# A change to a kernel

A Trainium2 kernel in raw Bass. Each change is traced through the code before it is run; then its result is given, and at the end why.

## The inputs

From the reference program:

~~~python
kernel_name = 'mk_seq_postln_d4_jaxref_r8_2ce64b'
~~~

The reference program's inputs, by name, type and shape:

~~~text
L0_attn_query: float32 [1, 2048, 128]
L0_attn_Wq: float32 [128, 128]
L0_attn_bq: float32 [128]
L0_attn_Wk: float32 [128, 128]
L0_attn_bk: float32 [128]
L0_attn_Wv: float32 [128, 128]
L0_attn_bv: float32 [128]
L0_attn_Wo: float32 [128, 128]
L0_attn_bo: float32 [128]
L0_ffn_router_w: float32 [8, 128]
L0_ffn_router_b: float32 [8]
L0_ffn_w1: float32 [8, 1024, 128]
L0_ffn_b1: float32 [8, 1024]
L0_ffn_w2: float32 [8, 128, 512]
L0_ffn_b2: float32 [8, 128]
L1_attn_Wq: float32 [128, 128]
L1_attn_bq: float32 [128]
L1_attn_Wk: float32 [128, 128]
L1_attn_bk: float32 [128]
L1_attn_Wv: float32 [128, 128]
L1_attn_bv: float32 [128]
L1_attn_Wo: float32 [128, 128]
L1_attn_bo: float32 [128]
L1_attn_decay_param: float32 []
L1_ffn_w1_w: float32 [512, 128]
L1_ffn_w1_s: float32 [512]
L1_ffn_w2_w: float32 [512, 128]
L1_ffn_w2_s: float32 [512]
L1_ffn_h1_w: float32 [512, 512]
L1_ffn_h1_s: float32 [512]
L1_ffn_h2_w: float32 [512, 512]
L1_ffn_h2_s: float32 [512]
L1_ffn_w3_w: float32 [128, 512]
L1_ffn_w3_s: float32 [128]
L2_attn_W_in: float32 [128, 256]
L2_attn_conv_x_w: float32 [4, 1, 128]
L2_attn_conv_x_b: float32 [128]
L2_attn_conv_z_w: float32 [4, 1, 128]
L2_attn_conv_z_b: float32 [128]
L2_attn_W_xdbl: float32 [128, 96]
L2_attn_W_dt: float32 [64, 128]
L2_attn_inv_dt: float32 [128]
L2_attn_D: float32 [128]
L2_attn_W_out: float32 [256, 128]
L2_attn_b_out: float32 [128]
L2_ffn_wqkv: float32 [2, 128, 1536]
L2_ffn_q_scale: float32 [2, 64]
L2_ffn_k_scale: float32 [2, 64]
L2_ffn_wo: float32 [2, 512, 128]
L2_ffn_ln_g: float32 [2, 128]
L2_ffn_ln_b: float32 [2, 128]
L2_ffn_w1: float32 [2, 128, 682]
L2_ffn_b1: float32 [2, 682]
L2_ffn_w2: float32 [2, 341, 128]
L2_ffn_b2: float32 [2, 128]
L3_attn_scaling: float32 [64]
L3_attn_qkv_w: float32 [1536, 128]
L3_attn_qkv_b: float32 [1536]
L3_attn_o_w: float32 [128, 1024]
L3_attn_o_b: float32 [128]
L3_ffn_w1_w: float32 [512, 128]
L3_ffn_w1_s: float32 [512]
L3_ffn_w2_w: float32 [512, 128]
L3_ffn_w2_s: float32 [512]
L3_ffn_h1_w: float32 [512, 512]
L3_ffn_h1_s: float32 [512]
L3_ffn_h2_w: float32 [512, 512]
L3_ffn_h2_s: float32 [512]
L3_ffn_w3_w: float32 [128, 512]
L3_ffn_w3_s: float32 [128]
~~~

## The kernel

This version passes the check below. Parts that the changes do not touch are left out, as marked.

~~~python
from contextlib import ExitStack
import numpy as np
import concourse.bass as bass
from concourse import mybir
F32 = mybir.dt.float32
BF16 = mybir.dt.bfloat16
F16 = mybir.dt.float16
I32 = mybir.dt.int32
U32 = mybir.dt.uint32
ALU = mybir.AluOpType
ACT = mybir.ActivationFunctionType
AX = mybir.AxisListType
T, P, NT, NB = 2048, 128, 16, 4
# ... lines 14 to 16 left out
SPEC = [
    ("ident", 128), ("bmask", 128), ("hmask", 16), ("sin", 16), ("cos", 16), ("ones", 128),
    ("b0", 384), ("bo0", 128), ("rb", 8), ("iota8", 8), ("mb1", 64), ("mb2", 8),
# ... lines 20 to 38 left out
        self.sem, self.base = sem, base
# ... lines 40 to 61 left out
        self.PS = ctx.enter_context(nc.psum_tensor("PS", [P, 8, 512], F32))
# ... lines 63 to 65 left out
    def counter(self, name, n):
        if name not in self.sems:
            if self.retired:
                self.sems[name], self.raised[name] = self.retired.pop()
            else:
                self.sems[name], self.raised[name] = self.ctx.enter_context(self.nc.semaphore("s_" + name)), 0
        base = self.raised[name]
        self.raised[name] = base + n
        return Signal(self.sems[name], base)
# ... lines 75 to 77 left out
    def c(self, name, a=0, b=None, p0=0, p1=P):
        o, w = OFF[name]
        return self.CB[p0:p1, o + a:o + (w if b is None else b)]
# ... lines 81 to 86 left out
    def bank(self, b, n=512, p0=0, p1=P):
# ... lines 88 to 96 left out
class Loads:
# ... lines 98 to 119 left out
    def sp_taps(self, e, after_l1):
        e.wait_ge(*after_l1.end(4))
        e.dma_start(self.k.W2[:, 0:1024], self.k.A["cw"].broadcast_to([P, 1024])).then_inc(self.cw.sem, 16)
# ... lines 123 to 138 left out
class Transpose:
# ... lines 140 to 159 left out
    def act(self, e):
        k = self.k
        for b in (1, 3):
            e.wait_ge(*self.done(b + 1))
            e.activation(k.XT[:, b * 512:(b + 1) * 512], k.bank(self.banks[1]), ACT.Copy).then_inc(self.odd.sem)
# ... lines 165 to 169 left out
class ShiftedTranspose:
# ... lines 171 to 178 left out
    def pe(self, e):
        k = self.k
        for b in range(NB):
            if self.rows:
                self.rows(e, b)
            if b >= 2:
                self.ready(e, b - 2)
            for j in range(4):
                i = e.transpose(k.PS[:, b % 2, j * 128:(j + 1) * 128], k.X[:, 4 * b + j, :], k.eye)
            i.then_inc(self.done.sem)
    def act(self, e):
        k = self.k
        for b in range(NB):
            e.wait_ge(*self.done(b + 1))
            e.activation(k.XT[64:128, b * 512 + 1:(b + 1) * 512 + 1], k.bank(b % 2, p0=64), ACT.Copy).then_inc(self.upper.sem)
    def dve(self, e):
        k = self.k
        for b in range(NB):
            e.wait_ge(*self.done(b + 1))
            e.tensor_copy(k.XT[0:64, b * 512:(b + 1) * 512], k.bank(b % 2, p1=64)).then_inc(self.lower.sem)
def rsqrt(k, e, o, v, n, slot, step, at):
    a, b = k.NR[:, 0, slot:slot + n], k.NR[:, 1, slot:slot + n]
    e.wait_ge(*step(at))
    e.tensor_single_scalar(a.bitcast(I32), v.bitcast(I32), 1, ALU.logical_shift_right).then_inc(step.sem)
    e.wait_ge(*step(at + 1))
    e.tensor_scalar(o.bitcast(I32), a.bitcast(I32), -1.0, 1597463007.0, ALU.mult, ALU.add).then_inc(step.sem)
    for r in range(3):
        e.wait_ge(*step(at + 2 + 3 * r))
        e.tensor_tensor(a, o, o, ALU.mult).then_inc(step.sem)
        e.wait_ge(*step(at + 3 + 3 * r))
        e.scalar_tensor_tensor(out=b, in0=a, scalar=-0.5, in1=v, op0=ALU.mult, op1=ALU.mult).then_inc(step.sem)
        e.wait_ge(*step(at + 4 + 3 * r))
        e.scalar_tensor_tensor(out=o, in0=b, scalar=1.5, in1=o, op0=ALU.add, op1=ALU.mult).then_inc(step.sem)
    return at + 11
class LayerNorm:
    STEPS = 13
    def __init__(self, k):
        self.k = k
        self.added = k.counter("ln_added", NB)
        self.stats = k.counter("ln_stats", 8 * NB)
        self.step = k.counter("ln_steps", self.STEPS)
        self.even = k.counter("x_even_rows", 8)
        self.odd = k.counter("x_odd_rows", 8)
    def rows(self, e, b):
        e.wait_ge(*self.even(2 * (b + 1)))
        e.wait_ge(*self.odd(2 * (b + 1)))
    def dve(self, e, b, src):
        self.dve_add(e, b, src)
        self.dve_stats(e, b)
    def dve_add(self, e, b, src):
        xs = self.k.X[:, 4 * b:4 * b + 4, :]
        e.tensor_tensor(xs, src, xs, ALU.add).then_inc(self.added.sem)
    def dve_stats(self, e, b, part=0, parts=1):
        k, n = self.k, 4 // parts
        xs = k.X[:, 4 * b:4 * b + 4, :]
        e.wait_ge(*self.added(b + 1))
        for j in range(n * part, n * part + n):
            e.bn_stats(k.ST[:, b, j, :], xs[:, j, :]).then_inc(self.stats.sem)
        e.wait_ge(*self.stats(8 * b + 2 * n * part + n))
        for j in range(n * part, n * part + n):
            e.bn_aggr(k.MV[:, b, j, :], k.ST[:, b, j, :]).then_inc(self.stats.sem)
    def dve_scale(self, e):
        k = self.k
        var, rs, off = self.scales()
        e.wait_ge(*self.stats(8 * NB))
        e.tensor_scalar(four4(var), k.MV[:, :, :, 1], 1e-5, None, ALU.add).then_inc(self.step.sem)
        at = rsqrt(k, e, rs, var, 16, 0, self.step, 1)
        e.wait_ge(*self.step(at))
        e.scalar_tensor_tensor(out=four4(off), in0=k.MV[:, :, :, 0], scalar=-1.0, in1=four4(rs), op0=ALU.mult, op1=ALU.mult).then_inc(self.step.sem)
        for t in range(0, NT, 2):
            e.tensor_scalar(k.X[:, t, :], k.X[:, t, :], k.MV[:, t // 4, t % 4, 0:1], rs[:, t:t + 1], ALU.subtract, ALU.mult).then_inc(self.even.sem)
    def act_scale(self, e):
        k = self.k
        var, rs, off = self.scales()
        e.wait_ge(*self.step(self.STEPS))
        for t in range(1, NT, 2):
            e.activation(k.X[:, t, :], k.X[:, t, :], ACT.Identity, scale=rs[:, t:t + 1], bias=off[:, t:t + 1]).then_inc(self.odd.sem)
    def scales(self):
        nr = self.k.NR
        return nr[:, 2, 0:16], nr[:, 2, 16:32], nr[:, 2, 32:48]
# ... lines 259 to 265 stand in the diff
        wk = k.wk
        self.wqkv, self.wo = k.W2[:, 0:384], k.W2[:, 384:512]
        tiles = lambda ap: ap.rearrange("p (t f) -> p t f", t=NT)
        self.Q, self.K, self.V = tiles(wk(0, 2048)), tiles(wk(2048, 2048)), tiles(wk(4096, NT * 129))
        o = 4096 + NT * 129
        self.TMP = [wk(o + i * 512, 512) for i in range(2)]
        o += 1024
        self.K4 = [four(wk(o + i * 512, 512)) for i in range(2)]
        o += 1024
        self.R = four(wk(o, 576))
        o += 576
        self.QT, self.CQT = wk(o, 2048), wk(o + 2048, 2048)
        o += 4096
        self.NUM = [wk(o + i * 288, 288) for i in range(3)]
        o += 864
        self.AO = tiles(wk(o, 2048))
        o += 2048
        self.SM = [wk(o + i * 64, 64) for i in range(2)]
        self.AT = self.QT
        self.xt = Transpose(k, self.x_loaded)
# ... lines 286 to 305 stand in the diff
        self.out = k.counter("l0_out", 4)
        self.ln = LayerNorm(k)
    def x_loaded(self, e, b):
        if not b:
            e.wait_ge(*self.ld.cb(16))
            e.wait_ge(*self.ld.x(16))
    def pe(self, e):
        k, PS = self.k, self.k.PS
        self.xt.pe(e)
        e.wait_ge(*self.ld.w2(16))
        def project(t):
            if t % 4 == 0:
                self.xt.ready(e, t // 4)
# ... lines 319 to 325 stand in the diff
        e.wait_ge(*self.ones(1))
        for t in range(NT + 1):
            if t + 3 < NT:
                project(t + 3)
# ... lines 330 to 336 stand in the diff
        for b in range(NB):
            if b >= 2:
                e.wait_ge(*self.qt(b - 1))
            else:
                e.wait_ge(*self.norm(64))
# ... lines 342 to 348 stand in the diff
                e.wait_ge(*self.cqt(t // 4 + 1))
            for br, src in enumerate((self.QT, self.CQT)):
                n = 2 * t + br
                if n >= 4:
                    e.wait_ge(*self.cosine(n - 3))
                e.matmul(k.bank(2 + n % 4, 288), src[:, t * 128:(t + 1) * 128], self.R[:, 2 * br:2 * br + 2, :], start=True, stop=True).then_inc(self.num.sem)
        for b in range(NB):
            if b >= 2:
                e.wait_ge(*self.at(b - 1))
            for j in range(4):
                e.wait_ge(*self.ao(4 * b + j + 1))
                i = e.transpose(PS[:, b % 2, j * 128:(j + 1) * 128], self.AO[:, 4 * b + j, :], k.eye)
            i.then_inc(self.aotr.sem)
        for b in range(NB):
            e.wait_ge(*self.at(b + 1))
            if b >= 2:
                e.wait_ge(*self.ln.added(b - 1))
            for j in range(4):
                t = 4 * b + j
                i = e.matmul(PS[:, 6 + b % 2, j * 128:(j + 1) * 128], self.AT[:, t * 128:(t + 1) * 128], self.wo, start=True, stop=True)
            i.then_inc(self.out.sem)
    def act(self, e):
        k, PS, c = self.k, self.k.PS, self.k.c
        self.xt.act(e)
# ... lines 373 to 379 stand in the diff
                kb, sn, cs = self.K4[u % 2], c("sin", u, u + 1), c("cos", u, u + 1)
                if u >= 2:
                    e.wait_ge(*self.kv(u - 1))
                e.wait_ge(*self.norm(4 * u + self.KN))
                e.activation(kb[:, 0, :], self.K[:, u, :], ACT.Copy, scale=sn)
                e.activation(kb[:, 1, :], self.K[:, u, :], ACT.Copy, scale=cs)
                e.wait_ge(*self.comp(u + 1))
                e.activation(kb[:, 3, :], kb[:, 2, :], ACT.Copy, scale=cs)
                e.activation(kb[:, 2, :], kb[:, 2, :], ACT.Copy, scale=sn).then_inc(self.scaled.sem)
        for b in range(NB):
            e.wait_ge(*self.qtr(b + 1))
            e.activation(self.QT[:, b * 512:(b + 1) * 512], k.bank(b % 2), ACT.Copy).then_inc(self.qt.sem)
        for t in range(NT):
            nb = self.NUM[t % 3]
            if t >= 3:
                e.wait_ge(*self.ao(t - 2))
            for i in range(2):
                n = 2 * t + i
                e.wait_ge(*self.num(n + 1))
                e.activation(nb[:, 144 * i:144 * i + 144], PS[:, 2 + n % 4, 0:144], ACT.Copy, scale=c("sin", t, t + 1)).then_inc(self.sine.sem)
        for b in range(NB):
            e.wait_ge(*self.aotr(b + 1))
            e.activation(self.AT[:, b * 512:(b + 1) * 512], k.bank(b % 2), ACT.Copy).then_inc(self.at.sem)
    def dve(self, e):
        k, PS, c = self.k, self.k.PS, self.k.c
        self.xt.dve(e)
        for t in range(NT + 1):
            u = t - 1
            if t < NT:
                bk, sm = (2, 3, 0, 1)[t % 4], self.SM[t % 2]
                qk = self.TMP[t % 2][:, 0:256]
                g = qk.rearrange("p (g d) -> p g d", d=8)
                if t >= 2:
                    e.wait_ge(*self.norm(4 * (t - 2) + self.QN))
                e.wait_ge(*self.proj(t + 1))
                e.tensor_tensor(qk, PS[:, bk, 0:256], c("b0", 0, 256), ALU.add).then_inc(self.soft.sem)
            if t:
                sv, gv = self.SM[u % 2][:, 32:64], self.TMP[u % 2][:, 0:256].rearrange("p (g d) -> p g d", d=8)
# ... lines 418 to 442 stand in the diff
            e.tensor_scalar(self.CQT[:, s_], self.QT[:, s_], -1.0, 1.0, ALU.mult, ALU.add).then_inc(self.cqt.sem)
        for t in range(NT + 1):
            if t < NT:
                nb = self.NUM[t % 3]
                for i in range(2):
                    n, half = 2 * t + i, nb[:, 144 * i:144 * i + 144]
                    e.wait_ge(*self.sine(n + 1))
                    e.scalar_tensor_tensor(out=half, in0=PS[:, 2 + n % 4, 144:288], scalar=c("cos", t, t + 1), in1=half, op0=ALU.mult, op1=ALU.add).then_inc(self.cosine.sem)
# ... lines 451 to 463 stand in the diff
            e.wait_ge(*self.out(b + 1))
            self.ln.dve(e, b, four(PS[:, 6 + b % 2, :]))
    def pool(self, e):
        k, c = self.k, self.k.c
        e.memset(self.V[:, :, 128], 1.0).then_inc(self.ones.sem)
        self.xt.ready(e, 3)
        e.tensor_tensor(k.X[:, :, :], k.X[:, :, :], c("bo0").unsqueeze(1).broadcast_to([P, NT, P]), ALU.add).then_inc(self.biased.sem)
        for t in range(NT):
            if t >= 2:
                e.wait_ge(*self.kv(t - 1))
            e.wait_ge(*self.norm(4 * t + self.KN))
# ... lines 475 to 481 stand in the diff
        self.k, self.ld = k, ld
        wk = k.wk
        self.XH, self.XL = wk(0, 1024).bitcast(F16), wk(1024, 1024).bitcast(F16)
        self.WH = [wk(2048 + x * 1536, 768).bitcast(F16) for x in range(8)]
        self.WL = [wk(2816 + x * 1536, 768).bitcast(F16) for x in range(8)]
        self.G3 = wk(14336, 1024).bitcast(BF16)
        self.GS = [wk(15360 + i * 512, 512) for i in range(2)]
        self.S1 = [wk(16384 + i * 512, 512) for i in range(4)]
        self.HP = [wk(18432 + i * 512, 512).bitcast(F16).rearrange("p (s n) -> p s n", s=2) for i in range(4)]
        self.TM = wk(20480, 512)
        self.ACC = [k.XB[:, :, :].rearrange("p t f -> p (t f)"), wk(20992, 512)]
        self.MB1, self.MB2 = wk(21504, 64), wk(21568, 8)
        by = lambda ap, w=8: ap.rearrange("p (t e) -> p t e", e=w)
        self.GP = by(k.XT[:, 1024:1792], 48).bitcast(BF16)
        self.G, self.L = by(k.XT[:, 1792:1920]), by(k.XT[:, 1920:2048])
        self.M8, self.IX, self.IF, self.O1 = (by(k.W2[:, i * 128:(i + 1) * 128]) for i in range(4))
        self.RG, self.GW = by(self.ACC[0][:, 0:128]), by(self.ACC[0][:, 128:192], 16)
        self.router = k.W2[:, 512:520]
        self.before = before
        self.begin = Barrier(k)
        self.xtr = k.counter("moe_x_transposed", 4)
        self.xh = k.counter("moe_x_high", 4)
        self.xl = k.counter("moe_x_low", 4)
        self.wh = k.counter("moe_w_high", 64)
        self.wl = k.counter("moe_w_low", 64)
        self.bias = k.counter("moe_biases", 2)
        self.zero = k.counter("moe_gates_zero", 1)
        self.logit = k.counter("moe_logits", 1)
        self.top = k.counter("moe_top", 46)
        self.gexp = k.counter("moe_gate_exp", 1)
        self.gtr = k.counter("moe_gates_transposed", 4)
        self.gt = k.counter("moe_gt", 4)
        self.up = k.counter("moe_up", 256)
        self.gbc = k.counter("moe_gate_spread", 32)
        self.gs = k.counter("moe_gate_row", 32)
        self.silu = k.counter("moe_silu", 128)
        self.gated = k.counter("moe_gated", 32)
        self.hid = k.counter("moe_hidden", 128)
        self.hh = k.counter("moe_hidden_high", 128)
        self.hl = k.counter("moe_hidden_low", 128)
        self.down = k.counter("moe_down", 128)
        self.summed = k.counter("moe_summed", 28)
        self.otr = k.counter("moe_out_transposed", 4)
        self.ln = LayerNorm(k)
    AHEAD = 4
    @staticmethod
    def job(i):
        return i // 32, i // 4 % 8, i % 4
    def w_parts(self, x, part):
        W0 = self.k.W0
        for src, o, n in ((W0[:, x * 1024:(x + 1) * 1024], 0, 256), (W0[:, 8192 + x * 512:8192 + (x + 1) * 512], 1024, 128)):
            yield src[:, part * n:(part + 1) * n], slice(o + part * n, o + (part + 1) * n)
    def pe(self, e):
        k, PS = self.k, self.k.PS
        self.begin.meet(e)
        for b in range(NB):
            self.before.rows(e, b)
            if b >= 2:
                e.wait_ge(*self.xl(b - 1))
            for j in range(4):
                i = e.transpose(PS[:, b % 2, j * 128:(j + 1) * 128], k.X[:, 4 * b + j, :], k.eye)
            i.then_inc(self.xtr.sem)
        for t in range(NT):
            if t % 4 == 0:
                e.wait_ge(*self.xh(t // 4 + 1))
            i = e.matmul(PS[:, 7, t * 8:t * 8 + 8], k.XT[:, t * 128:(t + 1) * 128], self.router, start=True, stop=True)
        i.then_inc(self.logit.sem)
        def first(i):
            b, x, kb = self.job(i)
            s_ = slice(b * 512, (b + 1) * 512)
            if i < 32 and not kb:
                e.wait_ge(*self.wl(8 * x + 8))
            if not i:
                e.wait_ge(*self.xl(4))
            for half in range(2):
                bk, o = (i % 2, kb * 128) if not half else (2 + i % 3, 512 + kb * 128)
                if not half and i >= 2:
                    e.wait_ge(*self.silu(i - 1))
                if half and i >= 3:
                    e.wait_ge(*self.hid(i - 2))
                e.matmul(k.bank(bk), self.WH[x][:, o:o + 128], self.XH[:, s_], start=True, stop=False)
                e.matmul(k.bank(bk), self.WL[x][:, o:o + 128], self.XH[:, s_], start=False, stop=False)
                e.matmul(k.bank(bk), self.WH[x][:, o:o + 128], self.XL[:, s_], start=False, stop=True).then_inc(self.up.sem)
# ... lines 565 to 615 left out
        k, PS = self.k, self.k.PS
# ... lines 617 to 622 left out
    def act(self, e):
# ... lines 624 to 626 left out
        def w_high(x, part):
            if not part:
                e.wait_ge(*self.ld.moe[x](32))
            for src, q in self.w_parts(x, part):
                e.activation(self.WH[x][:, q], src, ACT.Copy, scale=64.0).then_inc(self.wh.sem)
# ... lines 632 to 634 left out
        for b in range(NB):
            s_ = slice(b * 512, (b + 1) * 512)
            e.wait_ge(*self.xtr(b + 1))
            e.activation(k.XT[:, s_], k.bank(b % 2), ACT.Copy)
            e.activation(self.XH[:, s_], k.bank(b % 2), ACT.Copy).then_inc(self.xh.sem)
# ... lines 640 to 643 left out
        for i in range(128 + 1):
# ... lines 645 to 658 left out
            if 1 <= i:
# ... lines 660 to 663 left out
                e.activation(self.HP[j % 4][:, 0, :], self.S1[j % 4], ACT.Copy, scale=0.125).then_inc(self.hh.sem)
# ... lines 665 to 667 left out
    def act_gates(self, e, b):
        e.wait_ge(*self.gtr(b + 1))
        e.activation(self.G3[0:96, b * 512:(b + 1) * 512], self.k.bank(5, p1=96), ACT.Copy).then_inc(self.gt.sem)
    def act_spread(self, e, n):
# ... lines 672 to 674 left out
        e.activation(self.GS[n % 2], self.k.bank(5), ACT.Copy, scale=1.0 / 64).then_inc(self.gs.sem)
    def dve(self, e):
        k, PS, c = self.k, self.k.PS, self.k.c
# ... lines 678 to 732 left out
    def gates(self, e):
        k, PS, c, top = self.k, self.k.PS, self.k.c, self.top
        tok = lambda ap, w=8: ap.unsqueeze(2).broadcast_to([P, NT, w])
        G, L, M8, IX, IF, O1, RG, GW, GP = self.G, self.L, self.M8, self.IX, self.IF, self.O1, self.RG, self.GW, self.GP
        e.wait_ge(*self.logit(1))
        e.tensor_tensor(L, PS[:, 7, 0:128].rearrange("p (t e) -> p t e", t=NT), c("rb").unsqueeze(1).broadcast_to([P, NT, 8]), ALU.add).then_inc(top.sem)
# ... lines 739 to 750 left out
        e.reciprocal(GW[:, 2, :], GW[:, 2, :]).then_inc(top.sem)
        e.wait_ge(*top(37))
        e.tensor_tensor(GW[:, 3, :], GW[:, 1, :], GW[:, 2, :], ALU.mult).then_inc(top.sem)
        iota = c("iota8").unsqueeze(1).broadcast_to([P, NT, 8])
        e.tensor_tensor(G, iota, IF[:, :, 0:1].broadcast_to([P, NT, 8]), ALU.is_equal)
        e.tensor_tensor(O1, iota, IF[:, :, 1:2].broadcast_to([P, NT, 8]), ALU.is_equal).then_inc(top.sem)
# ... lines 757 to 784 left out
class DecayAttention:
# ... lines 786 to 788 left out
    def __init__(self, k, ld, before):
# ... lines 790 to 794 left out
        self.K, self.V = tiles(wk(4096, 2048)), tiles(wk(6144, 2048))
# ... lines 796 to 801 left out
        self.before = before
# ... lines 803 to 807 left out
        self.proj = k.counter("l1_qk", 8)
# ... lines 809 to 822 left out
    def pe(self, e):
        k, PS, w = self.k, self.k.PS, self.w
        self.begin.meet(e)
        self.xt.pe(e)
        for b in range(NB):
            s_ = slice(b * 512, (b + 1) * 512)
            self.xt.ready(e, b)
            for h in range(2):
# ... lines 831 to 833 left out
                e.matmul(k.bank(2 + n % 4), w[:, h * 128:(h + 1) * 128], k.XT[:, s_], start=True, stop=True).then_inc(self.proj.sem)
        for p in range(9):
# ... lines 836 to 844 left out
            if p:
# ... lines 846 to 850 left out
                for j in range(2):
                    t = 2 * u + j
                    i = e.matmul(PS[:, u % 2, j * 128:(j + 1) * 128], self.K[:, t, :], self.V[:, t, :], start=True, stop=True)
                i.then_inc(self.prod.sem)
        for b in range(NB + 1):
# ... lines 856 to 864 left out
            if b:
# ... lines 866 to 868 left out
                for j in range(4):
# ... lines 870 to 873 left out
                    i = e.matmul(o_, self.V[:, t, :], self.PT[u % 2][:, j * 128:(j + 1) * 128], start=t == 0, stop=True)
# ... lines 875 to 885 left out
    def act(self, e):
# ... lines 887 to 909 left out
        for b in range(NB):
            e.wait_ge(*self.outs(b + 1))
            e.activation(self.OT[:, b * 512:(b + 1) * 512], k.bank(2 + b), ACT.Copy).then_inc(self.ot.sem)
    def dve(self, e):
        k, PS, c, SC = self.k, self.k.PS, self.k.c, self.SC
# ... lines 915 to 929 left out
        for b in range(NB):
            s_, tb, at = slice(b * 512, (b + 1) * 512), self.TM[b], 5 * b
            e.wait_ge(*self.proj(2 * b + 1))
# ... lines 933 to 936 left out
            e.tensor_tensor(self.QDT[:, s_].rearrange("p (c n) -> p c n", n=128), self.QT[:, s_].rearrange("p (c n) -> p c n", n=128),
                            self.DROW.unsqueeze(1).broadcast_to([P, 4, 128]), ALU.mult).then_inc(self.qk.sem)
            e.wait_ge(*self.proj(2 * b + 2))
# ... lines 940 to 946 left out
        for p in range(10):
            if p < 8:
# ... lines 949 to 955 left out
                e.tensor_tensor(two(tb[:, 0:256]), p4[:, :, 0, :], bias[:, 0:1, :].broadcast_to([P, 2, 128]), ALU.add).then_inc(self.kvs.sem)
                e.tensor_tensor(self.V[:, 2 * p:2 * p + 2, :], p4[:, :, 1, :], bias[:, 1:2, :].broadcast_to([P, 2, 128]), ALU.add).then_inc(self.kvs.sem)
# ... lines 958 to 981 left out
        for b in range(NB):
# ... lines 983 to 985 left out
            e.tensor_tensor(four(self.PT[b % 2]), four(k.bank(6 + b % 2)), self.DT.unsqueeze(1).broadcast_to([P, 4, 128]), ALU.mult).then_inc(self.prob.sem)
# ... lines 987 to 990 left out
    def pool(self, e):
# ... lines 992 to 994 left out
        e.tensor_tensor(k.X[:, :, :], k.X[:, :, :], k.c("l1bo").unsqueeze(1).broadcast_to([P, NT, P]), ALU.add).then_inc(self.biased.sem)
class Ternary:
    BY = [2.0 ** -7, 2.0 ** -14]
    def __init__(self, k, W, aux, loaded, f, before, banks=(0, 1)):
# ... lines 999 to 1013 left out
        self.before, self.xbanks = before, banks
# ... lines 1015 to 1038 left out
        k, PS = self.k, self.k.PS
# ... lines 1040 to 1086 left out
    def act(self, e):
# ... lines 1088 to 1090 left out
        for i in range(4):
            q = slice(i * 256, (i + 1) * 256)
            e.activation(self.WP[0][:, q], self.W[:, q], ACT.Copy).then_inc(self.wh.sem)
        self.before.act_scale(e)
        for b in range(NB):
            s_ = slice(b * 512, (b + 1) * 512)
            e.wait_ge(*self.xtr(b + 1))
            e.activation(self.XP[0][:, s_], k.bank(self.xbanks[b % 2]), ACT.Copy).then_inc(self.xh.sem)
        for n in range(17):
# ... lines 1100 to 1105 left out
            if n:
                m = n - 1
                e.wait_ge(*self.gated(m + 1))
                e.activation(self.HA[0][:, m % 4, m // 4 * 512:(m // 4 + 1) * 512], self.GT[m % 3], ACT.Copy).then_inc(self.high0.sem)
        for i in range(4):
            e.activation(self.HP[1][0][:, i, :], self.h[1][:, i, :], ACT.Copy).then_inc(self.hh1.sem)
        e.wait_ge(*self.scales(3))
        for n in range(33):
# ... lines 1114 to 1121 left out
            if 1 <= n <= 16:
                m = n - 1
                e.wait_ge(*self.gelu(n))
                e.activation(self.HB[0][:, m % 4, m // 4 * 512:(m // 4 + 1) * 512], self.S1[m % 3], ACT.Copy, scale=self.BY[1]).then_inc(self.high1.sem)
    def dve(self, e):
        k, PS, c, f = self.k, self.k.PS, self.k.c, self.f
# ... lines 1128 to 1156 left out
        for b in range(NB):
# ... lines 1158 to 1160 left out
            e.tensor_tensor(k.XB[:, :, :], four(PS[:, 2 + (b + 4) % 6, :]), c(f + "s3").unsqueeze(1).broadcast_to([P, 4, P]), ALU.mult).then_inc(self.scaled.sem)
# ... lines 1162 to 1178 left out
class Mamba:
    UNITS = 32
    def __init__(self, k, ld, before, tables):
# ... lines 1182 to 1196 left out
        self.before = before
# ... lines 1198 to 1204 left out
        self.proj = k.counter("mb_proj", 4)
# ... lines 1206 to 1232 left out
    XBANK, LBANK, TBANK = (0, 1, 6, 7), (2, 3, 7, 7), (4, 5, 7, 7)
# ... lines 1234 to 1241 left out
        k, PS = self.k, self.k.PS
# ... lines 1243 to 1289 left out
    def pe_low(self, e, b):
# ... lines 1291 to 1296 left out
        e.matmul(self.k.PS[0:96, self.LBANK[b], :], self.w_x, self.U[:, b * 512:(b + 1) * 512], start=True, stop=True).then_inc(self.proj.sem)
# ... lines 1298 to 1341 left out
        PS = self.k.PS
# ... lines 1343 to 1403 left out
    def act_low(self, e, b):
        s_, bk = slice(b * 512, (b + 1) * 512), self.LBANK[b]
        e.wait_ge(*self.proj(b + 1))
        e.activation(self.LOW[0:64, s_], self.k.bank(bk, p1=64), ACT.Copy).then_inc(self.low.sem)
        e.activation(self.SPL[64:96, s_], self.k.bank(bk, p0=64, p1=96), ACT.Copy).then_inc(self.high.sem)
    def act_mid(self, e, b):
        s_ = slice(b * 512, (b + 1) * 512)
        e.wait_ge(*self.rem(b + 1))
        e.activation(self.SPL[32:64, s_], self.REM[b][32:64, :], ACT.Copy).then_inc(self.mid.sem)
# ... lines 1413 to 1436 left out
    def copy_c(self, e, u, b):
# ... lines 1438 to 1441 left out
        e.activation(self.CS[i % 4], self.k.bank(6), ACT.Copy).then_inc(self.cs.sem)
    def act_gate(self, e, b):
        e.wait_ge(*self.zconv(b + 1))
        e.activation(self.ZS[:, b * 512:(b + 1) * 512], self.k.bank(7), ACT.Copy).then_inc(self.zraw.sem)
    def dve(self, e):
        k, c, PS = self.k, self.k.c, self.k.PS
# ... lines 1448 to 1532 left out
    def pool(self, e):
        k = self.k
        e.wait_ge(*self.ld.cw(16))
        for i in range(2):
            w = self.w_in[:, i * 128:(i + 1) * 128].unsqueeze(1).broadcast_to([P, 4, 128])
# ... lines 1538 to 1540 left out
        e.tensor_tensor(k.X[:, :, :], k.X[:, :, :], k.c("bout").unsqueeze(1).broadcast_to([P, NT, P]), ALU.add).then_inc(self.biased.sem)
# ... lines 1542 to 1566 left out
class LocalTables:
# ... lines 1568 to 1571 left out
        self.both = k.W0[:, 7252:11348]
# ... lines 1573 to 1589 left out
    def pool(self, e, l, n):
# ... lines 1591 to 1593 left out
        scale = k.c("qks", a, a + 32).unsqueeze(1).broadcast_to([P, 8, 32])
# ... lines 1595 to 1603 left out
class LocalAttention:
    STEPS = 13
    def __init__(self, k, ld, l, tables, before=None):
        self.k, self.ld, self.l, self.begin, self.before = k, ld, l, Barrier(k), before
# ... lines 1608 to 1632 left out
        self.proj = k.counter("la_qk_proj", 16)
# ... lines 1634 to 1689 left out
    def pe_project(self, e, t):
# ... lines 1691 to 1699 left out
        e.matmul(k.bank(1), k.XT[:, s_], self.wqkv[:, 512:1024], start=True, stop=True).then_inc(self.proj.sem)
# ... lines 1701 to 1719 left out
    def pe_scores(self, e, t, hg):
        k, PS = self.k, self.k.PS
        q, at = self.QT[t % 2], t % 4 * 128
        lo, bk = 0 if t else 64, 2 * hg
# ... lines 1724 to 1734 left out
        mask = k.cb("maskS", lo, 192).unsqueeze(1).broadcast_to([P, 2, 192 - lo])
        for half in range(2):
            e.matmul(PS[:, bk + half, 0:384].rearrange("p (h n) -> p h n", h=2)[:, :, lo:192], k.cb("identb"), mask, start=True, stop=False)
        for j in range(2):
            for half in range(2):
                own = slice(64 * half, 64 * half + 64)
                m = e.matmul(PS[:, bk + half, j * 192 + lo:j * 192 + 192], q[own, 2 * hg + j, :], self.KT[own, 2 * hg + j, at + lo:at + 192], start=False, stop=j == 1)
        m.then_inc(self.sim.sem)
    def pe_turn_probs(self, e, t, hg):
        k, PS = self.k, self.k.PS
        px, bk = self.PX[t % 2], 2 + 2 * hg
# ... lines 1746 to 1754 left out
        for i in range(4):
            m = e.transpose(PS[:, bk, i * 128:(i + 1) * 128], px[:, hg * 4 + i, 64:192], k.eye)
        m.then_inc(self.ptr.sem)
        if t:
            for i in range(4):
                m = e.matmul(PS[64:128, bk + 1, i * 64:(i + 1) * 64], px[:, hg * 4 + i, 0:64], k.eye[:, 0:64], start=True, stop=True)
            m.then_inc(self.ptr2.sem)
    def pe_weigh(self, e, i):
        k, PS, t = self.k, self.k.PS, i - 4
        bk, v, before = 6 + i % 2, self.VV[t % 6], self.VV[(t - 1) % 6]
# ... lines 1765 to 1768 left out
        for j in range(4):
            if j % 2 == 0:
                e.wait_ge(*self.pt(self.turned(t, j // 2)))
            for q in range(2):
                h = 2 * j + q
                m = e.matmul(PS[64 * q:64 * q + 64, bk, j * 128:(j + 1) * 128], v[:, h, :], self.PT[:, h, 0:128], start=True, stop=True)
            if t:
                for q in range(2):
                    h = 2 * j + q
                    m = e.matmul(PS[64 * q:64 * q + 64, bk, j * 128:j * 128 + 64], before[:, h, :], self.PT[:, h, 128:192], start=False, stop=True, skip_group_check=True)
# ... lines 1779 to 1804 left out
    def act_project(self, e, t):
# ... lines 1806 to 1808 left out
        e.wait_ge(*self.proj(t + 1))
        e.activation(self.QK[t % 2].rearrange("p (b n) -> p b n", b=2), self.k.PS[:, 0:2, :], ACT.Copy).then_inc(self.qk.sem)
    def act_values(self, e, t):
# ... lines 1812 to 1814 left out
        e.activation(self.VV[t % 6], self.k.PS[:, 6 + (t + 1) % 2, :].rearrange("p (h d) -> p h d", h=8), ACT.Copy).then_inc(self.v.sem)
# ... lines 1816 to 1820 left out
    def act_turn_heads(self, e, t):
# ... lines 1822 to 1825 left out
        e.activation(self.QT[t % 2], k.PS[:, 4, :].rearrange("p (h n) -> p h n", h=4), ACT.Copy).then_inc(self.heads.sem)
        kt = k.PS[:, 5, :].rearrange("p (h n) -> p h n", h=4)
        e.activation(self.KT[:, :, 64 + t % 4 * 128:192 + t % 4 * 128], kt, ACT.Copy).then_inc(self.heads.sem)
        if t % 4 == 3 and t + 1 < NT:
            e.activation(self.KT[:, :, 0:64], kt[:, :, 64:128], ACT.Copy).then_inc(self.wrapped.sem)
    def act_exp(self, e, t, hg):
        nm, px, den, lo = self.NM[t % 2], self.PX[t % 2], self.DEN[t % 2], 0 if t else 64
# ... lines 1833 to 1837 left out
        for i in range(4):
            h, c0 = hg * 4 + i, (i // 2) * 192
            m = e.activation(px[:, h, lo:192], self.k.PS[:, 2 * hg + i % 2, c0 + lo:c0 + 192], ACT.Exp, bias=nm[:, h:h + 1], scale=1.0, accum_out=den[:, 0, h:h + 1])
        m.then_inc(self.exp.sem)
    def act_turn_probs(self, e, t, hg):
        k, hs, bk = self.k, slice(hg * 4, hg * 4 + 4), 2 + 2 * hg
# ... lines 1844 to 1846 left out
        e.activation(self.PT[:, hs, 0:128], k.bank(bk).rearrange("p (h n) -> p h n", h=4), ACT.Copy).then_inc(self.pt.sem)
        if t:
            e.wait_ge(*self.ptr2(2 * (t - 1) + hg + 1))
            e.activation(self.PT[64:128, hs, 128:192], k.PS[64:128, bk + 1, 0:256].rearrange("p (h n) -> p h n", h=4), ACT.Copy).then_inc(self.pt.sem)
    def act_weigh(self, e, i):
# ... lines 1852 to 1855 left out
        e.activation(self.OTT, self.k.bank(6 + i % 2), ACT.Copy).then_inc(self.ott.sem)
    def dve(self, e):
# ... lines 1858 to 1867 left out
        for i in range(NT + 5):
# ... lines 1869 to 1875 left out
            if 3 <= i < NT + 3:
                den = self.DEN[(i - 3) % 2]
                e.wait_ge(*self.exp(2 * (i - 3) + 2))
                e.reciprocal(den[:, 1, :], den[:, 0, :]).then_inc(self.rden.sem)
# ... lines 1880 to 1888 left out
            if 1 <= i <= NT:
# ... lines 1890 to 1892 left out
                e.tensor_tensor(r4, r4, self.RS.unsqueeze(2).broadcast_to([P, 16, 64]), ALU.mult).then_inc(self.rot.sem)
            if 2 <= i < NT + 2:
                self.dve_top(e, i - 2, 1)
    def dve_cosines(self, e, t):
# ... lines 1897 to 1900 left out
        e.tensor_tensor(four_(self.RO[t % 2]), four_(self.QK[t % 2]), self.CT[:, t, :, :].unsqueeze(2).broadcast_to([P, 2, 8, 64]), ALU.mult).then_inc(self.cos.sem)
# ... lines 1902 to 1920 left out
    def pool(self, e):
# ... lines 1922 to 1924 left out
        for i in range(1, NT + 3):
            if i <= NT:
# ... lines 1927 to 1932 left out
                for hf in range(2):
                    e.tensor_tensor(p5[:, :, :, hf, :], q5[:, :, :, 1 - hf, :],
                                    self.SN[:, t, :, hf * 32:hf * 32 + 32].unsqueeze(2).broadcast_to([P, 2, 8, 32]), ALU.mult).then_inc(self.sin.sem)
            if 3 <= i:
                t = i - 3
                px, den, lo = self.PX[t % 2], self.DEN[t % 2], 0 if t else 64
                e.wait_ge(*self.rden(t + 1))
                for hg in range(2):
                    hs = slice(hg * 4, hg * 4 + 4)
                    e.tensor_tensor(px[:, hs, lo:192], px[:, hs, lo:192], den[:, 1, hs].unsqueeze(2).broadcast_to([P, 4, 192 - lo]), ALU.mult).then_inc(self.prob.sem)
class LocalFeedForward:
# ... lines 1944 to 1975 left out
        k, PS = self.k, self.k.PS
# ... lines 1977 to 2035 left out
        k, c, l, nr, PS = self.k, self.k.c, self.l, self.k.NR, self.k.PS
# ... lines 2037 to 2078 left out
    def pool(self, e):
# ... lines 2080 to 2090 left out
        e.tensor_tensor(k.X[:, :, :], k.X[:, :, :], row.unsqueeze(1).broadcast_to([P, NT, P]), ALU.add).then_inc(self.biased.sem)
class LastConstants:
# ... lines 2093 to 2103 left out
    def pe(self, e):
        k = self.k
        e.wait_ge(*self.ld.l3w(16))
        for p in range(8):
            i = e.matmul(k.bank(7, 128), k.c("vbc", p // 2, p // 2 + 1).broadcast_to([P, P]), self.ow[:, p, :], start=p == 0, stop=p == 7)
# ... lines 2109 to 2123 left out
    def pool(self, e):
# ... lines 2125 to 2127 left out
        e.tensor_copy(self.WK2.rearrange("p (h a d) -> p h a d", a=2, d=64), heads(self.wkv[:, 0:256]).unsqueeze(2).broadcast_to([P, 4, 2, 64])).then_inc(done.sem)
# ... lines 2129 to 2140 left out
class Attention:
# ... lines 2142 to 2147 left out
    def __init__(self, k, ld, const, before):
# ... lines 2149 to 2169 left out
        self.V = k.W0[:, 0:4096].rearrange("p (t g d) -> p t g d", t=NT, g=4)
# ... lines 2171 to 2173 left out
        self.before = before
# ... lines 2175 to 2202 left out
        self.den = k.counter("l3_denominators", 32)
# ... lines 2204 to 2294 left out
    def pe_max(self, e, ji, u):
# ... lines 2296 to 2304 left out
        bk = self.max_bank(n_)
# ... lines 2306 to 2309 left out
        e.matmul(k.bank(bk), q[0:64, ts_], self.KH[0:64, g, ks], start=True, stop=True)
        e.matmul(k.bank(bk + 1), q[64:128, ts_], self.KH[64:128, g, ks], start=True, stop=True).then_inc(self.maxs.sem)
    def pe_row(self, e, ji):
        k, PS = self.k, self.k.PS
# ... lines 2314 to 2318 left out
        for t in range(4):
            for i in range(2):
                m = e.matmul(PS[64 * i:64 * i + 64, 5, t * 128:(t + 1) * 128], self.NM[ji % 2][:, t, i:i + 1].broadcast_to([P, 64]), k.cb("identb"), start=True, stop=True)
# ... lines 2322 to 2337 left out
    def pe_weigh(self, e, ji, kt):
# ... lines 2339 to 2342 left out
        for i in range(2):
            m = e.matmul(k.PS[64 * i:64 * i + 64, 4, :], self.V[:, kt, g, :], self.PTB[kt // 2 % 2][:, kt % 2, i, :], start=kt == 0, stop=kt == NT - 1)
        m.then_inc(self.pv.sem)
    def pe_sum(self, e, ji):
# ... lines 2347 to 2357 left out
        m.then_inc(self.den.sem)
    def pe_products(self, e, b):
        PS = self.k.PS
# ... lines 2361 to 2367 left out
        PS = self.k.PS
# ... lines 2369 to 2401 left out
    def act_keys(self, e, n):
        k, c, g, b, bk = self.k, self.k.c, n // 4, n % 4, n % 3
        s_, bias = slice(b * 512, (b + 1) * 512), c("kb", g, g + 1)
        e.wait_ge(*self.kproj(n + 1))
        e.activation(self.KH[:, g, s_], k.bank(bk), ACT.Identity, bias=bias).then_inc(self.khigh.sem)
        if g:
            e.activation(self.KF[n - 4], k.bank(bk), ACT.Identity, bias=bias).then_inc(self.kfull.sem)
    def act_values(self, e, t):
        k, n = self.k, 16 + t
        e.wait_ge(*self.vproj(t + 1))
        e.activation(self.V[:, t, :, :], k.bank(n % 3, 256).rearrange("p (g d) -> p g d", g=4), ACT.Copy).then_inc(self.v.sem)
# ... lines 2413 to 2421 left out
    def act_row(self, e, ji):
# ... lines 2423 to 2425 left out
        e.activation(self.MX[ji % 2], self.k.bank(5), ACT.Copy).then_inc(self.rows.sem)
# ... lines 2427 to 2434 left out
    def act_output(self, e, ji):
# ... lines 2436 to 2438 left out
        e.activation(self.OU, self.k.bank(4), ACT.Copy).then_inc(self.ou.sem)
    def act_denominators(self, e, ji):
        e.wait_ge(*self.den(ji + 1))
        if ji:
            e.wait_ge(*self.dstored(16 * ji))
        e.activation(self.DN, self.k.bank(5), ACT.Copy).then_inc(self.dcopy.sem)
    def sp(self, e):
        for ji in range(31):
# ... lines 2447 to 2457 left out
            for i in range(2):
                e.dma_start(self.RC[64 * i:64 * i + 64, :], self.rdens[i:i + 1, :].broadcast_to([64, 512])).then_inc(self.rwide.sem, 16)
# ... lines 2460 to 2501 left out
    def dve_keys(self, e, n):
        k, g, b, bk = self.k, n // 4, n % 4, n % 3
        e.wait_ge(*self.khigh(n + 1))
        s_ = slice(b * 512, (b + 1) * 512)
        e.scalar_tensor_tensor(out=self.KL[:, g, s_], in0=k.bank(bk), scalar=k.c("kb", g, g + 1), in1=self.KH[:, g, s_], op0=ALU.add, op1=ALU.subtract).then_inc(self.klow0.sem)
# ... lines 2507 to 2511 left out
    def dve_max(self, e, ji, u):
# ... lines 2513 to 2517 left out
        bk = self.max_bank(16 * ji + u)
        e.tensor_reduce(self.PM[ji % 2][:, u // 4, :, u % 4], self.k.PS[:, bk:bk + 2, :], AX.X, ALU.max).then_inc(self.maxes.sem)
# ... lines 2520 to 2524 left out
    def dve_sum(self, e, ji, kt):
# ... lines 2526 to 2528 left out
        if not kt and ji >= 2:
            e.wait_ge(*self.den(ji - 1))
# ... lines 2531 to 2540 left out
    def dve_invert(self, e, ji):
# ... lines 2542 to 2544 left out
        e.reciprocal(self.R8, self.D8).then_inc(self.rden.sem)
    def dve_last_invert(self, e):
        e.wait_ge(*self.den(32))
        e.wait_ge(*self.ot(31))
        for j in range(4):
            s_ = slice(j * 128, (j + 1) * 128)
            e.reciprocal(self.RC[:, s_], self.k.PS[:, 5, s_]).then_inc(self.rden.sem)
    def pool(self, e):
# ... lines 2553 to 2560 left out
        e.tensor_tensor(k.X[:, :, :], k.X[:, :, :], self.const.OB.unsqueeze(1).broadcast_to([P, NT, P]), ALU.add).then_inc(self.biased.sem)
# ... lines 2562 to 2573 left out
    def pool_sum(self, e, ji, kt):
# ... lines 2575 to 2577 left out
        if not kt and ji >= 2:
            e.wait_ge(*self.den(ji - 1))
# ... lines 2580 to 2659 left out
def rows(v):
    return np.broadcast_to(v.reshape(1, -1), (P, v.size))
# ... lines 2662 to 2670 left out
def lay_out(i):
# ... lines 2672 to 2676 left out
    s["bmask"] = (ar[:, None] // 8 == ar[None] // 8).astype(f)
# ... lines 2678 to 2681 left out
    s["b0"] = rows(np.concatenate([i["L0_attn_bq"], i["L0_attn_bk"], i["L0_attn_bv"]]))
# ... lines 2683 to 2690 left out
    s["decay"] = np.broadcast_to(np.asarray(i["L1_attn_decay_param"]).reshape(1, 1), (P, 1))
# ... lines 2692 to 2753 left out
    inv = (f(1.0) / f(10000.0) ** (half / f(64))).astype(f)
    fr = t.astype(f)[:, None] * inv[None]
# ... lines 2756 to 2773 left out
~~~

## The check

Each version is built for the chip and then run in the instruction-level simulator with its race detector on. The run must end, and the outputs must be finite and agree with the reference within bounds. A version can fail by a data race, a semaphore race, a deadlock, NaN or inf, wrong values, a read of memory that it has not written, or a refusal by the build. The simulator fills memory that was never written with NaN and refuses most reads of bytes that still belong to an earlier tile.

## Change 1, to the kernel above

~~~diff
--- before.py
+++ after.py
@@ -259,7 +259,7 @@
 def four4(ap):
     return ap.rearrange("p (s j) -> p s j", j=4)
 class L0Attention:
-    BIAS, MAX, SHIFT, VBIAS = range(1, 5)
+    BIAS, MAX, SHIFT = range(1, 4)
     SUM, INV, KN, QN = range(1, 5)
     def __init__(self, k, ld):
         self.k, self.ld = k, ld
@@ -286,20 +286,22 @@
         self.ones = k.counter("v_ones", 1)
         self.biased = k.counter("x_biased", 1)
         self.proj = k.counter("l0_qkv", 16)
-        self.soft = k.counter("l0_shifted", 64)
+        self.soft = k.counter("l0_shifted", 48)
+        self.v = k.counter("l0_v", 16)
         self.exps = k.counter("l0_exp", 16)
         self.norm = k.counter("l0_normed", 64)
         self.comp = k.counter("l0_complement", 16)
         self.scaled = k.counter("l0_k_scaled", 16)
         self.kv = k.counter("l0_kv", 16)
-        self.r = k.counter("l0_r", 8)
+        self.r = k.counter("l0_r", 12)
         self.qtr = k.counter("l0_q_transposed", 4)
         self.qt = k.counter("l0_qt", 4)
         self.cqt = k.counter("l0_cqt", 4)
         self.num = k.counter("l0_numerators", 32)
         self.sine = k.counter("l0_sine_part", 32)
         self.cosine = k.counter("l0_cosine_part", 32)
-        self.quot = k.counter("l0_quotient", 48)
+        self.inv = k.counter("l0_inverse", 32)
+        self.quot = k.counter("l0_quotient", 16)
         self.ao = k.counter("l0_ao", 16)
         self.aotr = k.counter("l0_ao_transposed", 4)
         self.at = k.counter("l0_at", 4)
@@ -319,7 +321,8 @@
             if t == 2:
                 self.xt.ready(e, 3)
             if t >= 4:
-                e.wait_ge(*self.soft(4 * (t - 4) + self.VBIAS))
+                e.wait_ge(*self.soft(3 * (t - 4) + self.BIAS))
+                e.wait_ge(*self.v(t - 3))
             e.matmul(k.bank((2, 3, 0, 1)[t % 4], 384), k.XT[:, t * 128:(t + 1) * 128], self.wqkv, start=True, stop=True).then_inc(self.proj.sem)
         for t in range(3):
             project(t)
@@ -330,7 +333,7 @@
             if t:
                 u = t - 1
                 e.wait_ge(*self.scaled(u + 1))
-                e.wait_ge(*self.soft(4 * u + self.VBIAS))
+                e.wait_ge(*self.v(u + 1))
                 for s in range(4):
                     i = e.matmul(k.bank(4 + s, 129), self.K4[u % 2][:, s, :], self.V[:, u, 0:129], start=u == 0, stop=u == NT - 1)
                 i.then_inc(self.kv.sem)
@@ -342,7 +345,7 @@
             for j in range(4):
                 i = e.transpose(PS[:, b % 2, j * 128:(j + 1) * 128], self.Q[:, 4 * b + j, :], k.eye)
             i.then_inc(self.qtr.sem)
-        e.wait_ge(*self.r(8))
+        e.wait_ge(*self.r(12))
         for t in range(NT):
             if t % 4 == 0:
                 e.wait_ge(*self.qt(t // 4 + 1))
@@ -373,7 +376,9 @@
         for t in range(NT + 1):
             if t < NT:
                 qk = self.TMP[t % 2][:, 0:256]
-                e.wait_ge(*self.soft(4 * t + self.SHIFT))
+                e.wait_ge(*self.soft(3 * t + self.BIAS))
+                e.activation(self.V[:, t, 0:128], PS[:, (2, 3, 0, 1)[t % 4], 256:384], ACT.Copy).then_inc(self.v.sem)
+                e.wait_ge(*self.soft(3 * t + self.SHIFT))
                 e.activation(qk, qk, ACT.Exp).then_inc(self.exps.sem)
             if t:
                 u = t - 1
@@ -418,25 +423,26 @@
                 e.wait_ge(*self.exps(u + 1))
                 e.tensor_reduce(sv, gv, AX.X, ALU.add).then_inc(self.norm.sem)
             if t < NT:
-                e.wait_ge(*self.soft(4 * t + self.BIAS))
+                e.wait_ge(*self.soft(3 * t + self.BIAS))
                 e.tensor_reduce(sm[:, 0:32], g, AX.X, ALU.max).then_inc(self.soft.sem)
             if t:
                 e.wait_ge(*self.norm(4 * u + self.SUM))
                 e.reciprocal(sv, sv).then_inc(self.norm.sem)
             if t < NT:
-                e.wait_ge(*self.soft(4 * t + self.MAX))
+                e.wait_ge(*self.soft(3 * t + self.MAX))
                 e.tensor_tensor(g, g, sm[:, 0:32].unsqueeze(2).broadcast_to([P, 32, 8]), ALU.subtract).then_inc(self.soft.sem)
             if t:
                 r = sv.unsqueeze(2).broadcast_to([P, 32, 8])
                 e.wait_ge(*self.norm(4 * u + self.INV))
                 e.tensor_tensor(self.K[:, u, :].rearrange("p (g d) -> p g d", d=8), gv[:, 16:32, :], r[:, 16:32, :], ALU.mult).then_inc(self.norm.sem)
                 e.tensor_tensor(self.Q[:, u, :].rearrange("p (g d) -> p g d", d=8), gv[:, 0:16, :], r[:, 0:16, :], ALU.mult).then_inc(self.norm.sem)
-            if t < NT:
-                e.tensor_tensor(self.V[:, t, 0:128], PS[:, bk, 256:384], c("b0", 256, 384), ALU.add).then_inc(self.soft.sem)
         e.wait_ge(*self.kv(16))
         for s in range(4):
-            e.tensor_tensor(self.R[:, s, 0:128], PS[:, 4 + s, 0:128], c("bmask"), ALU.mult).then_inc(self.r.sem)
+            e.scalar_tensor_tensor(out=self.R[:, s, 0:128], in0=c("b0", 256, 384), scalar=PS[:, 4 + s, 128:129], in1=PS[:, 4 + s, 0:128], op0=ALU.mult, op1=ALU.add).then_inc(self.r.sem)
             e.tensor_scalar(self.R[:, s, 128:144], c("hmask"), PS[:, 4 + s, 128:129], None, ALU.mult).then_inc(self.r.sem)
+        for s in range(4):
+            e.wait_ge(*self.r(2 * s + 1))
+            e.tensor_tensor(self.R[:, s, 0:128], self.R[:, s, 0:128], c("bmask"), ALU.mult).then_inc(self.r.sem)
         for b in range(NB):
             s_ = slice(b * 512, (b + 1) * 512)
             e.wait_ge(*self.qt(b + 1))
@@ -451,13 +457,11 @@
             if t:
                 u = t - 1
                 n2 = self.NUM[u % 3].rearrange("p (b f) -> p b f", b=2)
-                den, nv = n2[:, :, 128:144], n2[:, :, 0:128].rearrange("p b (h d) -> p b h d", d=8)
+                den = n2[:, :, 128:144]
                 e.wait_ge(*self.cosine(2 * u + 2))
-                e.tensor_scalar(den, den, 1e-6, None, ALU.max).then_inc(self.quot.sem)
-                e.wait_ge(*self.quot(3 * u + 1))
-                e.reciprocal(den, den).then_inc(self.quot.sem)
-                e.wait_ge(*self.quot(3 * u + 2))
-                e.tensor_tensor(nv, nv, den.unsqueeze(3).broadcast_to([P, 2, 16, 8]), ALU.mult).then_inc(self.quot.sem)
+                e.tensor_scalar(den, den, 1e-6, None, ALU.max).then_inc(self.inv.sem)
+                e.wait_ge(*self.inv(2 * u + 1))
+                e.reciprocal(den, den).then_inc(self.inv.sem)
         for b in range(NB):
             if not b:
                 e.wait_ge(*self.biased(1))
@@ -475,7 +479,11 @@
             e.tensor_scalar(self.K4[t % 2][:, 2, :], self.K[:, t, :], -1.0, 1.0, ALU.mult, ALU.add).then_inc(self.comp.sem)
         for t in range(NT):
             nb = self.NUM[t % 3]
-            e.wait_ge(*self.quot(3 * t + 3))
+            n2 = nb.rearrange("p (b f) -> p b f", b=2)
+            den, nv = n2[:, :, 128:144], n2[:, :, 0:128].rearrange("p b (h d) -> p b h d", d=8)
+            e.wait_ge(*self.inv(2 * t + 2))
+            e.tensor_tensor(nv, nv, den.unsqueeze(3).broadcast_to([P, 2, 16, 8]), ALU.mult).then_inc(self.quot.sem)
+            e.wait_ge(*self.quot(t + 1))
             e.tensor_tensor(self.AO[:, t, :], nb[:, 0:128], nb[:, 144:272], ALU.add).then_inc(self.ao.sem)
 class Experts:
     def __init__(self, k, ld, before):
~~~

### Trace

1. The diff, hunk by hunk.
 - Constants: `VBIAS` goes; `BIAS, MAX, SHIFT` = 1, 2, 3.
 - Counters: `soft` 64 to 48, `r` 8 to 12, `quot` 48 to 16; new `v` (16) and `inv` (32).
 - PE `project`: the reuse guard of banks 2, 3, 0, 1 becomes `soft` plus `v`.
 - PE key-value product: waits `v(u + 1)` before reading `V`.
 - PE numerators: wait `r(12)`.
 - ACT: copies PSUM columns 256:384 to `V[:, t, 0:128]`.
 - DVE: V add removed; `R` built by a `scalar_tensor_tensor` on banks 4 to 7, then masked in place.
 - DVE: the multiplication by the reciprocal removed.
 - Pool: does that multiplication on `NUM[t % 3]`, then the addition into `AO`.

2. Values of `soft`. DVE increments at bias add, max and subtract, in that order. For t=0 these are 1, 2, 3; for t=7, 22, 23, 24; for t=15, 46, 47, 48. The waits `3 * t + BIAS`, `+ MAX`, `+ SHIFT` give exactly the producer before each use. The total 48 equals the declaration. All increments come from DVE, a strict FIFO, so no other producer can meet a wait. Both PE waits that named `VBIAS` are replaced, and no printed use of it remains.

3. ACT's read of the projection bank. At t=0 PE writes bank 2 and raises `proj`. DVE reads columns 0:256 after `proj(1)` and raises `soft` to 1. ACT waits for 1 and reads columns 256:384. Could ACT and DVE meet in one bank? DVE's max and subtract for that t work on `TMP` and `SM`; its next PSUM read is t=1 in bank 3. The wait on BIAS therefore separates the readers, as the Trainium skill's PSUM page requires per bank and quadrant. The operand is legal: ScalarE may read PSUM and write SBUF.

4. Overwrites of those banks. At t=4 PE waits `soft(1)` and `v(1)` before bank 2; at t=9, `soft(16)` and `v(6)` for tile 5, both in bank 3; at t=15, `soft(34)` and `v(12)` for tile 11, bank 1. Both readers are covered.

5. Q transposes into banks 0 and 1. With b=0 and 1 PE waits only `norm(64)`. Tile 14 used bank 0 and tile 15 bank 1. Formerly `norm(64)`, raised by DVE after its V adds, covered those reads; now ACT does them. Is anything missing? PE's loop reaches t=16 with u=15 and executes `e.wait_ge(*self.v(u + 1))`, `v(16)`, before the last key-value matmuls, which precede the transposes in PE order. Matmuls start and complete in program order, and later ones sit behind that wait. This closes.

6. Writers and readers of `V`. Rows are 129 wide. ACT writes 0:128, Pool's memset writes only column 128, so the two never share bytes. PE waits `ones(1)` and `v(u + 1)` before reading all 129 columns. At u=0 that is `v(1)`, at u=15 `v(16)`. No column is unwritten. Each tile of `V` has its own slot, so ACT overwrites nothing still in use.

7. Cycle check across the first loop. ACT at t does the copy and exp, then scales u=t-1. DVE's bias of t needs `norm(4 * (t - 2) + 4)`, raised at its own iteration t-1, and `proj(t + 1)`. PE issues project(t) at its iteration t-3, needing `v(t - 3)`, ACT's copy of tile t-4. For t=7: PE iteration 4 needs ACT's copy of tile 3, made before ACT's scaling of tile 2. PE's earlier product of tile 2 needs `scaled(3)`, from ACT's iteration 3. ACT there needs DVE's tile 3, `kv(1)` from PE's product of tile 0, and the chain of tile 2, including `comp(3)` from Pool. Dependencies step backward in t, so no cycle forms. At t=15 the same holds, and t=16 has no projection.

8. The algebra. The old product was the sum over tokens of K4 times (V + b). The new one is K4 times V, plus b times the sum of K4. Column 128 of `V` is 1.0, so `PS[:, 4 + s, 128:129]` is that sum for each key feature on the partition. `b0` is broadcast over rows, and its 256:384 slice is the value bias per column. Hence `in0 * scalar + in1` is right for all four s, including the complement branches, since each has its own sum. The mask is applied after both terms. Values remain fp32.

9. Operands of that instruction: in0 is SBUF, in1 PSUM, and the scalar a PSUM `[P, 1]`. The Trainium skill's PSUM page allows one tensor input from PSUM and does not count pointer scalars. The masked `tensor_tensor` has two SBUF inputs, both starting at partition 0.

10. Values of `r`. The first loop raises 1 (s=0 product), 2 (s=0 hmask), up to 7 and 8. The second waits `2 * s + 1`: 1, 3, 5, 7, precisely the write of columns 0:128 of that s. This supplies the semaphore that the Trainium skill's Vector page names among the cures for a same-engine read after write. The mask raises 9 to 12. PE waits 12, so `R` is whole, and DVE has left banks 4 and 5 before numerators use `2 + n % 4`.

11. Denominators. DVE waits `cosine(2 * u + 2)`, clamps and raises `inv` to 2u+1, waits it, inverts and raises 2u+2. At u=0: 1 and 2; u=8: 17 and 18; u=15: 31 and 32. Pool waits `inv(2 * t + 2)`: 2, 18, 32. The same DVE wait followed both cosine writes, so `nv` is final as well as `den`.

12. Pool's multiplication. `nv` is `[P, 2, 16, 8]` with steps 144, 8, 1, and `den` has steps 144, 1, 0; both address SBUF, so the ban on Pool reading PSUM is not touched. The two regions 0:128 and 128:144 in each half do not overlap. Pool raises `quot` to t+1 and waits for it before the add, at t=0 for 1, at t=15 for 16. Each Q7 core keeps its own partitions, and the wait fences completion anyway.

13. Reuse of `NUM`. ACT writes `NUM[0]` at t=3 after `ao(1)`, Pool's last use of tile 0. At t=15 it waits `ao(13)`, tile 12, also slot 0. DVE touches a slot only after `sine` and finishes with `inv`, before Pool begins. Does this make a cycle? Pool t needs DVE's inversion of t, done in DVE iteration t+1 after cosines of t+1; those need ACT sines of t+1, which need `ao(t - 1)`, tile t-2. Backward again, so it closes. The last inversion occurs at DVE iteration 16, which has no cosine.

14. Semaphore supply. Two names are added. `counter` takes a retired semaphore or a new one, and the lines that retire them and the total are left out; neither a shortage nor a bad reuse can be established from the printed code. Space in SBUF does not grow.

15. Forecast. Every changed count, operand and hand-over closes, and no fault was found. The riskiest new access is ACT's read of banks 0 and 1 for tiles 14 and 15 against the Q transposes; PE's `e.wait_ge(*self.v(u + 1))` at u=15 closes it. The unseen semaphore total is the residual doubt. The version is expected to pass.

Verdict before the run: it passes the check (chance of passing: 90 in 100).

### Result

The version passed the check. It also gave the right result on a Trainium2 chip.

## Why change 1 passed

A near version failed with a data race:

~~~text
PsumBankConflict: PSUM bank conflict (core 0): Activation READ(PS) and the earlier DVE READ(PS) both use PSUM bank 2, partitions 0-31, and nothing orders them: the earlier instruction is DVE instruction #3 and engine Activation is only synchronized with DVE instructions through #1.
Prior Instruction I-22393 : DVE TensorTensor wait:S[s_l0_qkv]>=1 out=[dt.float32@WK_set+6160:[[21700, 128], [1, 256]]] in=[dt.float32@PS_set+1024:[[4096, 128], [1, 256]], dt.float32@CB_set+432:[[2921, 128], [1, 256]]] op=AluOpType.add  update:S[s_l0_shifted]++1
[cut]
~~~

From that version to this one:

~~~diff
--- before.py
+++ after.py
@@ -377,5 +377,5 @@
             if t < NT:
                 qk = self.TMP[t % 2][:, 0:256]
-                e.wait_ge(*self.proj(t + 1))
+                e.wait_ge(*self.soft(3 * t + self.BIAS))
                 e.activation(self.V[:, t, 0:128], PS[:, (2, 3, 0, 1)[t % 4], 256:384], ACT.Copy).then_inc(self.v.sem)
                 e.wait_ge(*self.soft(3 * t + self.SHIFT))
~~~

The easiest place to break is ACT's new read of the projection bank. At t=0, PE fills bank 2. DVE adds the query and key bias from columns 0:256, and ACT copies columns 256:384. Both only read, and the columns are disjoint. The rule, from the PSUM page and enforced by the message, is that two engines must not access one bank and quadrant at once, reads against reads included.

`e.wait_ge(*self.soft(3 * t + self.BIAS))` keeps them apart. For t=0 it waits for 1, which the bias add itself raises on completion.

The near version waited `proj(t + 1)` there. That orders ACT after PE but not after DVE. Its message names that pair: the Activation read and DVE instruction #3, TensorTensor, waiting `s_l0_qkv` >= 1 and updating `s_l0_shifted`. Activation was synchronized with DVE only through #1.

The bank stays protected afterwards. PE waits for both `soft` and `v` before projecting into it again, and `v(16)` precedes the Q transposes that reuse banks 0 and 1.

The result also rests on sound algebra: column 128 of `V` is 1.0, so the later bias term uses the sum of each K4 branch before masking.

The trace in hindsight. Step 3 decided it: it asked whether ACT and DVE could meet in one bank and closed the question with the BIAS wait, which is the very line that separates the near version. Recounted: `soft` reaches 48, `r` 12, `inv` 32, `quot` 16 and `v` 16. Step 15 ranked the later reuse of banks 0 and 1 as riskiest; the near run shows a hazard at bank 2 instead, already closed in step 3. Step 14 rested on left-out lines for the semaphore supply; the simulator pass settles that the build found enough, and the separate chip run gave the right result.

To carry over. When part of a PSUM bank's evacuation moves to another engine and both engines read the same quadrant, check that one reader waits on the other reader's completion, not only on the matmul, even if both only read disjoint columns. Check too that every later writer of the bank waits for both readers.
